# A change to a kernel

A Trainium2 kernel in Tile. Each change is traced through the code before it is run; then its result is given, and at the end why.

## The inputs

From the reference program:

~~~python
kernel_name = 'mk_decoder_postln_d4_seqx_r8_1b4884'
~~~

The reference program's inputs, by name, type and shape:

~~~text
x: float32 [128, 64, 128]
ctx_1024: float32 [128, 64, 128]
mask_BxS2_ik0: int32 [128, 64]
mask_Bx1xSxS2_bk0: bool [128, 1, 64, 64]
L0_attn_gate_w: float32 [128, 8]
L0_attn_gate_b: float32 [8]
L0_attn_w1: float32 [8, 128, 512]
L0_attn_b1: float32 [8, 512]
L0_attn_w2: float32 [8, 512, 128]
L0_attn_b2: float32 [8, 128]
L0_xattn_Wq: float32 [128, 128]
L0_xattn_bq: float32 [128]
L0_xattn_Wk: float32 [128, 128]
L0_xattn_bk: float32 [128]
L0_xattn_Wv: float32 [128, 128]
L0_xattn_bv: float32 [128]
L0_ffn_W1: float32 [512, 128]
L0_ffn_b1: float32 [512]
L0_ffn_W2: float32 [128, 512]
L0_ffn_b2: float32 [128]
L1_attn_Wq: float32 [128, 128]
L1_attn_Wk: float32 [128, 128]
L1_attn_Wv: float32 [128, 128]
L1_attn_Wo: float32 [128, 128]
L1_attn_lambda_q1: float32 [8]
L1_attn_lambda_k1: float32 [8]
L1_attn_lambda_q2: float32 [8]
L1_attn_lambda_k2: float32 [8]
L1_xattn_W_q: float32 [128, 128]
L1_xattn_W_k: float32 [128, 128]
L1_xattn_W_v: float32 [128, 128]
L1_xattn_b_v: float32 [128]
L1_xattn_W_o: float32 [128, 128]
L1_xattn_b_o: float32 [128]
L1_ffn_router_w: float32 [32, 128]
L1_ffn_router_b: float32 [32]
L1_ffn_weights1: float32 [32, 128, 32]
L1_ffn_bias1: float32 [32, 32]
L1_ffn_weights2: float32 [32, 32, 128]
L1_ffn_bias2: float32 [32, 128]
L2_attn_Wq: float32 [128, 128]
L2_attn_Wk: float32 [64, 128]
L2_attn_Wv: float32 [64, 128]
L2_attn_Wo: float32 [128, 128]
L2_attn_bo: float32 [128]
L2_xattn_q_w: float32 [128, 128]
L2_xattn_q_b: float32 [128]
L2_xattn_k_w: float32 [128, 128]
L2_xattn_k_b: float32 [128]
L2_xattn_v_w: float32 [128, 128]
L2_xattn_v_b: float32 [128]
L2_ffn_dw_kernel: float32 [128, 1, 3]
L2_ffn_dw_bias: float32 [128]
L2_ffn_pw_w: float32 [128, 128]
L2_ffn_pw_b: float32 [128]
L2_ffn_router_w: float32 [8, 128]
L2_ffn_router_b: float32 [8]
L2_ffn_expert_w: float32 [8, 128, 128]
L2_ffn_expert_b: float32 [8, 128]
L2_ffn_out_w: float32 [128, 128]
L2_ffn_out_b: float32 [128]
L2_ffn_norm_w: float32 [128]
L2_ffn_ff_down_w: float32 [32, 128]
L2_ffn_ff_down_b: float32 [32]
L2_ffn_ff_up_w: float32 [128, 32]
L2_ffn_ff_up_b: float32 [128]
L3_attn_W_qkva: float32 [384, 128]
L3_attn_gamma: float32 [128]
L3_xattn_Wq: float32 [128, 128]
L3_xattn_bq: float32 [128]
L3_xattn_Wk: float32 [128, 128]
L3_xattn_bk: float32 [128]
L3_xattn_Wv: float32 [128, 128]
L3_xattn_bv: float32 [128]
L3_xattn_Wo: float32 [128, 128]
L3_xattn_bo: float32 [128]
L3_ffn_wg: float32 [128, 8]
L3_ffn_W1: float32 [8, 128, 512]
L3_ffn_b1: float32 [8, 512]
L3_ffn_W2: float32 [8, 512, 128]
L3_ffn_b2: float32 [8, 128]
~~~

## The kernel

This version passes the check below. Parts that the changes do not touch are left out, as marked.

~~~python
import math
from contextlib import ExitStack, nullcontext
import numpy as np
import concourse.bass as bass
import concourse.tile as tile
from concourse import mybir
from concourse.masks import make_identity
from concourse._compat import with_exitstack
F32 = mybir.dt.float32
BF16 = mybir.dt.bfloat16
I32 = mybir.dt.int32
U8 = mybir.dt.uint8
AF = mybir.ActivationFunctionType
ALU = mybir.AluOpType
AX = mybir.AxisListType
PSUM = bass.MemoryType.PSUM
DRAM = bass.MemoryType.DRAM
P = 128
B, S, D = 128, 64, 128
NTOK = B * S
TPC = 4
CT = TPC * P
BPC = CT // S
NC = NTOK // CT
H, HD = 16, 8
FF, FK = 512, 4
E8, E32 = 8, 32
CAP = int(NTOK / E8 * 1.25) + 1
TMAX = 40
GR = 256
MOE_BATCHES = [range(0, 3), range(3, 8), range(8, 16)]
SWITCH_BATCHES = [range(0, 10), range(10, 16)]
LAMBDA_INIT = 0.8 - 0.6 * math.exp(-0.3 * 1)
LN_EPS = 1e-5
NEG = -1e30
SELBIG = float(2.0**100)
RSQRT_SEED = 1597463007.0
SPACES = {
# ... lines 39 to 42 left out
LAYER_WEIGHTS = ["l0x", "l0f", "l1a", "l1x", "l1f", "l2a", "l2x", "l2f", "l3a", "l3x"]
def _rope_tables():
    f32 = np.float32
    inv = (1.0 / 10000.0 ** (np.arange(0, HD, 2, dtype=f32) / f32(HD))).astype(f32)
    pos = np.arange(S, dtype=f32)
    freqs = np.repeat(pos[:, None] * inv[None, :], 2, axis=-1)
    sv = ((np.arange(0, HD, 2, dtype=f32) + f32(0.4 * HD)) / f32(1.4 * HD)).astype(f32)
    power = (pos - S // 2) / f32(512.0)
    sc = (sv[None, :] ** power[:, None]).astype(f32)
    sc = np.concatenate([sc, sc], axis=-1)
    c, s = np.cos(freqs), np.sin(freqs)
    rows = [np.tile(t.T, (H, 1)) for t in (c * sc, s * sc, c * (1.0 / sc), s * (1.0 / sc))]
    return np.stack(rows, 1).astype(f32)
def _constants():
# ... lines 57 to 61 left out
    hmask = (p[:, None] // HD % 4 == np.arange(4)[None]).astype(f32)
    vm2 = (par[:, None] == np.arange(2)[None]).astype(f32)
    rev8 = np.broadcast_to(E8 - np.arange(E8), (P, E8)).astype(f32)
    rev32 = np.broadcast_to(E32 - np.arange(E32), (P, E32)).astype(f32)
    iota = np.broadcast_to(np.arange(P), (P, P)).astype(f32)
    token = (P * np.arange(NTOK // P)[None] + p[:, None]).astype(f32)
    out["small"] = np.concatenate([hmask, vm2, rev8, rev32, iota, token], 1)
    g, r = p // 32, p % 32
    at = r[:, None] + 32 * np.arange(2)[None]
# ... lines 71 to 77 left out
    one = (r[:, None] == np.arange(32)[None]).astype(f32)
# ... lines 79 to 92 left out
_SMALL = {}
_o = 0
for _n, _w in (("hmask", 4), ("vm2", 2), ("rev8", 8), ("rev32", 32), ("iota", P), ("token", NTOK // P)):
    _SMALL[_n] = (_o, _o + _w)
    _o += _w
def _square(w):
    return w.reshape(P, -1, P)
def _tall(w):
    return w.reshape(-1, P, P).transpose(1, 0, 2)
_WEIGHTS = {
# ... lines 103 to 114 left out
    "l2f": lambda i: [
# ... lines 116 to 118 left out
        np.tile(i["L2_ffn_ff_up_w"].T, (4, 1))[:, None, :],
# ... lines 120 to 123 left out
_NBLOCKS = {"l0x": 3, "l0f": 8, "l1a": 6, "l1x": 4, "l1f": 16, "l2a": 4, "l2x": 3, "l2f": 11, "l3a": 3, "l3x": 4}
_COLS = [
# ... lines 126 to 135 left out
    ("downb", 1, lambda i: np.tile(i["L2_ffn_ff_down_b"], 4)[:, None]),
# ... lines 137 to 146 left out
_ROWS = [
# ... lines 148 to 161 left out
_ROW_WIDTH = {"gateb": 8, "l1frb": 32, "l2frb": 8, "lam": 32}
def _spans(names_widths):
    at, o = {}, 0
    for n, w in names_widths:
        at[n] = (o, o + w)
        o += w
    return at, o
_COL_AT, _NCOL = _spans([(n, w) for n, w, _ in _COLS])
_ROW_AT, _NROW = _spans([(n, _ROW_WIDTH.get(n, P)) for n, _ in _ROWS])
# ... lines 171 to 189 left out
def tile_decoder(ctx: ExitStack, tc: tile.TileContext, a, out):
    nc = tc.nc
    const = ctx.enter_context(tc.tile_pool(name="const", bufs=1))
    slots = ctx.enter_context(tc.tile_pool(name="slots", bufs=1))
    space = ctx.enter_context(tc.tile_pool(name="space", bufs=2))
    sm = ctx.enter_context(tc.tile_pool(name="sm", bufs=2))
    psA = ctx.enter_context(tc.tile_pool(name="psA", bufs=5, space=PSUM))
    psB = ctx.enter_context(tc.tile_pool(name="psB", bufs=3, space=PSUM))
    dram = ctx.enter_context(tc.tile_pool(name="dram", bufs=1, space=DRAM))
    mm = nc.tensor.matmul
    V, A, G = nc.vector, nc.scalar, nc.gpsimd
# ... lines 201 to 203 left out
    def resident(name, shape, src, eng=None):
        t = const.tile(shape, F32, tag=name, name=name)
        (eng or nc.sync).dma_start(out=t, in_=src)
        return t
    def work(tag, shape=(P, 512), name=None, dt=F32):
        width, bufs = SPACES[tag]
        t = space.tile([P, width], F32, tag=tag, name=name or tag, bufs=bufs)
        n = math.prod(shape[1:])
        t = t if dt == F32 else t.bitcast(dt)
        t = t[: shape[0], :n]
        if len(shape) > 2:
            ax = "abcd"[: len(shape) - 1]
            t = t.rearrange(f"p ({' '.join(ax)}) -> p {' '.join(ax)}", **dict(zip(ax[1:], shape[2:])))
        return t
    X = [const.tile([P, TPC, D], F32, tag=f"x{c}", name=f"x{c}") for c in range(NC)]
# ... lines 219 to 222 left out
    def slot(n, shape, name):
        return slots.tile(list(shape), F32, tag=f"slot{n}", name=name)
# ... lines 225 to 228 left out
    W = {}
    def load_weights(n):
        if 0 < n < 11:
            name = LAYER_WEIGHTS[n - 1]
            parts = []
            for o in range(0, _NBLOCKS[name], 8):
                k = min(8, _NBLOCKS[name] - o)
                parts.append(work("wts", (P, k, P), f"w_{name}{o}"))
                nc.sync.dma_start(out=parts[-1], in_=a["w_" + name][:, o : o + k, :])
            W[n] = parts[0] if len(parts) == 1 else parts
    def table(name, shape, src):
        t = work("tab", shape, name)
        nc.sync.dma_start(out=t, in_=src)
        return t
    def col(n):
        return cols[:, _COL_AT[n][0] : _COL_AT[n][1]]
    def row(n):
        return rows[:, _ROW_AT[n][0] : _ROW_AT[n][1]]
    def sc(n):
        return small[:, _SMALL[n][0] : _SMALL[n][1]]
    ident = const.tile([P, P], F32, tag="ident", name="ident")
    make_identity(nc, ident)
    def bank(name):
        return psB.tile([P, 512], F32, tag="m", name=name)
    def wide(name):
        return psA.tile([P, 512], F32, tag="s", name=name)
    def transposed(src, name, bias=None, scale=None, pad=False):
        ps = bank(f"{name}_ps")
        for t in range(TPC):
            nc.tensor.transpose(ps[:, t * P : (t + 1) * P], src[:, t, :], ident)
        dst = work(name)
        if bias is not None:
            A.activation(dst, ps, AF.Identity, bias=bias)
        elif scale is not None:
            A.activation(dst, ps, AF.Identity, scale=scale)
        else:
            A.copy(dst, ps)
        return dst
    def rsqrt(v, n, name):
        y = sm.tile([P, n], F32, tag=f"rsy{n}", name=f"{name}_y")
        u = sm.tile([P, n], F32, tag=f"rsu{n}", name=f"{name}_u", bufs=1)
        b = sm.tile([P, n], I32, tag=f"rsb{n}", name=f"{name}_b", bufs=1)
        V.tensor_single_scalar(b, v.bitcast(I32), 1, ALU.logical_shift_right)
        V.tensor_scalar(y.bitcast(I32), b, -1.0, RSQRT_SEED, ALU.mult, ALU.add)
        for _ in range(3):
            V.tensor_tensor(u, y, y, ALU.mult)
            V.scalar_tensor_tensor(u, u, -0.5, v, ALU.mult, ALU.mult)
            V.scalar_tensor_tensor(y, u, 1.5, y, ALU.add, ALU.mult)
        return y
    def ln_stats(r, v):
        st = sm.tile([P, TPC, 6], F32, tag="lnst", name="lnst")
        mv = sm.tile([P, TPC, 2], F32, tag="lnmv", name="lnmv")
        for t in range(TPC):
            V.bn_stats(st[:, t, :], r[:, t, :])
        for t in range(TPC):
            V.bn_aggr(mv[:, t, :], st[:, t, :])
        V.tensor_scalar(v, mv[:, :, 1], LN_EPS, None, ALU.add)
        return mv
    def ln_apply(c, r, mv, y, store=False, on_act=False):
        if on_act:
            s = sm.tile([P, TPC], F32, tag="lns", name="lns")
            V.scalar_tensor_tensor(s, mv[:, :, 0], -1.0, y, ALU.mult, ALU.mult)
        for t in range(TPC):
            if on_act:
                A.activation(X[c][:, t, :], r[:, t, :], AF.Identity, bias=s[:, t : t + 1], scale=y[:, t : t + 1])
            else:
                G.tensor_scalar(X[c][:, t, :], r[:, t, :], mv[:, t, 0:1], y[:, t : t + 1], ALU.subtract, ALU.mult)
        if store:
            nc.sync.dma_start(out=out_v[c], in_=X[c])
    def layernorm(c, r, store=False, on_act=False):
        v = sm.tile([P, TPC], F32, tag="lnv", name="lnv")
        mv = ln_stats(r, v)
        ln_apply(c, r, mv, rsqrt(v, TPC, "ln"), store, on_act)
    def with_bias(c, name):
        xb = work("r", (P, TPC, D), "xb")
        G.tensor_tensor(xb, X[c], row(name)[:, None, :].to_broadcast([P, TPC, D]), ALU.add)
        return xb
    def added(c, y, base=None):
        r = work("r", (P, TPC, D)) if base is None else base
        V.tensor_tensor(r, y.rearrange("p (t d) -> p t d", t=TPC), X[c] if base is None else base, ALU.add)
        return r
    def add_norm(c, y, base=None):
        layernorm(c, added(c, y, base))
    def pipelined(items, first, second):
        state = None
        for i in items:
            new = first(i)
            if state is not None:
                second(*state)
            state = (i, new)
        second(*state)
    def first_of(l, n, revn, shape, name, s=None, oh=None):
        m = sm.tile([P, TMAX, 1], F32, tag="fo_m", name=f"{name}_m")[:, : shape[1]]
        full = [*shape, n]
        V.tensor_reduce(m[:, :, 0], l, AX.X, ALU.max)
        if s is None:
            s = sm.tile(full, F32, tag=f"fo_s{shape[1]}_{n}", name=f"{name}_s")
            oh = sm.tile(full, F32, tag=f"fo_o{shape[1]}_{n}", name=f"{name}_o", bufs=4)
        V.tensor_tensor(s, l, m.to_broadcast(full), ALU.is_equal)
        V.tensor_tensor(s, s, sc(revn)[:, None, :].to_broadcast(full), ALU.mult)
        k = sm.tile([P, TMAX, 1], F32, tag="fo_k", name=f"{name}_k")[:, : shape[1]]
        V.tensor_reduce(k[:, :, 0], s, AX.X, ALU.max)
        V.tensor_tensor(oh, s, k.to_broadcast(full), ALU.is_equal)
        return oh, m
    def logits(srcT, w, n, bias, name, l=None):
        ps = bank(f"{name}_ps")
        for t in range(TPC):
            mm(ps[:, t * n : (t + 1) * n], srcT[:, t * P : (t + 1) * P], w, start=True, stop=True)
        if l is None:
            l = sm.tile([P, TPC, n], F32, tag=f"lg{n}", name=name)
        v = ps[:, : TPC * n].rearrange("p (t e) -> p t e", t=TPC)
        V.tensor_tensor(l, v, bias[:, None, :].to_broadcast([P, TPC, n]), ALU.add)
        return l
    def top2(R, n):
        full = [P, n, E8]
        l, s, o1, o2, w = (R[:, k] for k in range(5))
        _, m1 = first_of(l, E8, "rev8", [P, n], "t21", s, o1)
        V.scalar_tensor_tensor(l, o1, NEG, l, ALU.mult, ALU.add)
        _, m2 = first_of(l, E8, "rev8", [P, n], "t22", s, o2)
        d = sm.tile([P, n, 1], F32, tag="t2d", name="t2d")
        V.tensor_tensor(d, m1, m2, ALU.subtract)
        A.activation(d, d, AF.Tanh, scale=0.5)
        V.tensor_tensor(w, o1, o2, ALU.add)
        V.tensor_tensor(s, o1, o2, ALU.subtract)
        V.tensor_tensor(s, s, d.to_broadcast(full), ALU.mult)
        V.tensor_tensor(w, w, s, ALU.add)
        V.tensor_scalar(w, w, 0.5, None, ALU.mult)
        return w
    class Sorted:
        def __init__(s, which, top, batches, src, wg, bias, act, cap=None, store=False):
            s.which, s.top, s.batches, s.src, s.wg, s.bias, s.act, s.cap, s.store = which, top, batches, src, wg, bias, act, cap, store
            s.at, s.loaded, s.done, s.carry = {}, {}, set(), None
            s.rout = [dram.tile([s.count(b) * GR, D], F32, tag=f"{which}_rout{b}", name=f"{which}_rout{b}") for b in range(len(batches))]
            s.items = [(b, g) for b in range(len(batches)) for g in range(s.count(b))]
            s.n, s.last, s.yo_ins = 0, None, None
        def count(s, b):
            return (s.top * len(s.batches[b]) * CT + E8 * (GR - 1)) // GR
        def plan_steps(s, b):
            return 4 + len(s.batches[b]) * (1 + s.top)
        def plan(s, b):
            cs, K = s.batches[b], s.top
            T, G_ = len(cs) * TPC, s.count(b)
            full = [P, T, E8]
            per = 1024 // (T * E8)
            R = [work("tab", (P, per, T * E8), f"plan{n}") for n in range(2)]
            LG, sc_, o1, ahead, ts, x, *more = (R[k // per][:, k % per].rearrange("p (t e) -> p t e", t=T) for k in range(2 * per))
            o2, oh = more[:2] if K == 2 else (None, o1)
            def gate(i, xT):
                ps = bank("lg_ps")
                for t in range(TPC):
                    mm(ps[:, t * E8 : (t + 1) * E8], xT[:, t * P : (t + 1) * P], col(s.wg), start=True, stop=True)
                to, l = LG[:, i * TPC : (i + 1) * TPC], ps[:, : TPC * E8].rearrange("p (t e) -> p t e", t=TPC)
                if s.bias:
                    V.tensor_tensor(to, l, row(s.bias)[:, None, :].to_broadcast([P, TPC, E8]), ALU.add)
                else:
                    V.tensor_copy(to, l)
# ... lines 385 to 393 left out
            share = sm.tile([P, 2, TMAX], F32, tag=f"plw{b}", name="plw", bufs=1)[:, :K, :T]
            _, m1 = first_of(LG, E8, "rev8", [P, T], "p1", sc_, o1)
            if K == 2:
                V.scalar_tensor_tensor(LG, o1, NEG, LG, ALU.mult, ALU.add)
                _, m2 = first_of(LG, E8, "rev8", [P, T], "p2", sc_, o2)
                d = sm.tile([P, TMAX], F32, tag="pld", name="pld", bufs=1)[:, :T]
                V.tensor_tensor(d, m1[:, :, 0], m2[:, :, 0], ALU.subtract)
                A.activation(share[:, 0], d, AF.Sigmoid)
                A.activation(share[:, 1], d, AF.Sigmoid, scale=-1.0)
                V.tensor_tensor(oh, o1, o2, ALU.add)
            else:
                V.tensor_tensor(x, LG, m1.to_broadcast(full), ALU.subtract)
                A.activation(x, x, AF.Exp)
                V.tensor_reduce(share[:, 0], x, AX.X, ALU.add)
                V.reciprocal(share[:, 0], share[:, 0])
# ... lines 409 to 418 left out
            n = sm.tile([P, 3, E8], F32, tag="pln", name="pln")
            ni = sm.tile([P, E8], I32, tag="plni", name="plni")
# ... lines 421 to 424 left out
            V.tensor_tensor_scan(n[:, 1], ones[:, :E8], n[:, 0], 0.0, ALU.mult, ALU.add)
            V.tensor_tensor(n[:, 2], n[:, 1], n[:, 0], ALU.subtract)
            V.tensor_scalar(n[:, 2], n[:, 2], float(GR), None, ALU.mult)
            if s.cap:
                carry = sm.tile([P, E8], F32, tag="plr", name="plr")
                if s.carry is None:
                    V.tensor_copy(carry, ahead[:, T - 1, :])
                else:
                    V.tensor_tensor(carry, ahead[:, T - 1, :], s.carry, ALU.add)
            V.tensor_tensor(ahead, ahead, ts, ALU.subtract)
            V.tensor_tensor(ahead, ahead, inn[:, : T * E8].rearrange("p (t e) -> p t e", t=T), ALU.add)
            pos = sm.tile([P, 2, TMAX], F32, tag="plp", name="plp", bufs=1)[:, :K, :T]
# ... lines 437 to 446 left out
            where = sm.tile([P, 2, TMAX], I32, tag=f"pli{b}", name="pli", bufs=1)[:, :K, :T]
# ... lines 448 to 451 left out
            hl = sm.tile([P, 2, 2, TMAX], I32, tag="plhi", name="plhi", bufs=1)[:, :, :K, :T]
            hf = sm.tile([P, 2, 2, TMAX], F32, tag="plhf", name="plhf", bufs=1)[:, :, :K, :T]
# ... lines 454 to 457 left out
            V.tensor_tensor(
                cmp, n[:, 1][:, None, :].to_broadcast([P, G_, E8]), sc("iota")[:, :G_, None].to_broadcast([P, G_, E8]), ALU.is_le
            )
            gf = sm.tile([P, 40], F32, tag="plg", name="plg", bufs=1)[:, :G_]
            whose = sm.tile([P, 40], I32, tag=f"plh{b}", name="plh", bufs=1)[:, :G_]
# ... lines 463 to 467 left out
            tf = sm.tile([P, 80], F32, tag="pltf", name="pltf", bufs=1)[:, :nb]
            def place(one, first):
                ps = bank("tok_ps")[:, :nb]
                for t in range(TPC):
                    mm(ps, one[:, t, 0, :], one[:, t, 1, :nb], start=(t == 0), stop=(t == TPC - 1))
                if first:
                    V.tensor_copy(tf, ps)
                else:
                    V.tensor_tensor(tf, tf, ps, ALU.add)
            behind = None
            for i in range(len(cs)):
                for k in range(K):
                    one = work("wts", (P, TPC, 2, P), "one")
                    for t in range(TPC):
                        n_ = i * TPC + t
                        V.tensor_scalar(one[:, t, 0, :], sc("iota"), hf[:, 1, k, n_ : n_ + 1], None, ALU.is_equal)
                        tok = sc("token")[:, s.first(b) + n_ : s.first(b) + n_ + 1]
                        V.tensor_scalar(one[:, t, 1, :nb], sc("iota")[:, :nb], hf[:, 0, k, n_ : n_ + 1], tok, ALU.is_equal, ALU.mult)
                    if behind is not None:
                        place(behind, (i, k) == (0, 1) or (K == 1 and i == 1))
# ... lines 488 to 490 left out
            tokens = sm.tile([P, 80], I32, tag=f"plt{b}", name="plt", bufs=1)[:, :nb]
# ... lines 492 to 494 left out
        def first(s, b):
            return s.batches[b][0] * TPC if s.src is not None and len(s.src) == 1 else 0
# ... lines 497 to 517 left out
        def hidden(s, n):
# ... lines 519 to 525 left out
            for k in range(0, FK, 2):
                ps = wide("h_ps")
                for j in range(2):
                    mm(ps[:, j * GR : (j + 1) * GR], w1[:, (k + j) * P : (k + j + 1) * P], ebT, start=True, stop=True)
                for j in range(2):
                    s.act_ins = A.activation(hT[:, k + j, :], ps[:, j * GR : (j + 1) * GR], s.act, bias=v[:, k + j : k + j + 1])
            return hT
        def output(s, n, hT):
            b, g = s.items[n]
            _, w2, v, _ = s.loaded.pop(n)
            y = bank("y")
            for i in range(2):
                for k in range(FK):
                    mm(y[:, i * P : (i + 1) * P], hT[:, k, i * P : (i + 1) * P], w2[:, k, :], start=(k == 0), stop=(k == FK - 1))
            yo = work("o", (P, 2, D), "yo")
            s.yo_ins = V.tensor_tensor(yo, y[:, :GR].rearrange("p (i d) -> p i d", i=2), v[:, FK:][:, None, :].to_broadcast([P, 2, D]), ALU.add)
            nc.sync.dma_start(out=s.rout[b][g * GR : (g + 1) * GR, :].rearrange("(i p) d -> p i d", p=P), in_=yo)
        def finish(s, b):
            where, share, _, _ = s.at[b]
            K, rows_ = s.top, s.count(b) * GR
            for i, c in enumerate(s.batches[b]):
# ... lines 547 to 562 left out
                v = sm.tile([P, TPC], F32, tag="lnv", name="lnv")
# ... lines 564 to 567 left out
                s.done.add(c)
                yield
        def all_groups(s):
            nb = len(s.batches)
            for n in range(2):
                s.fetch(n)
            for b in range(nb):
                aside = []
                if b + 1 < nb:
                    aside.append([s.plan(b + 1), s.plan_steps(b + 1), 0])
                if b > 0:
                    aside.append([s.finish(b - 1), (TPC + 3) * len(s.batches[b - 1]), 0])
                total = s.count(b)
                for g in range(total):
                    if s.n + 2 < len(s.items):
                        s.fetch(s.n + 2)
                    hT = s.hidden(s.n)
                    if s.last:
                        s.output(*s.last)
                    s.last = (s.n, hT)
                    s.n += 1
                    with ExitStack() as behind:
                        for i in (s.gather, s.act_ins, s.yo_ins):
                            behind.enter_context(tc.issue_after(i.ins) if i else nullcontext())
                        for x in aside:
                            while x[2] < -(-x[1] * (g + 1) * 12 // (total * 11)):
                                next(x[0], None)
                                x[2] += 1
                for x in aside:
                    for _ in x[0]:
                        pass
            s.output(*s.last)
    moe = Sorted("l0", 2, MOE_BATCHES, [a["x"]], "gatew", "gateb", AF.Gelu_apprx_tanh)
    moe_end = moe.finish(len(MOE_BATCHES) - 1)
    def moe_top2():
        for _ in moe.plan(0):
            pass
        moe.all_groups()
    def moe_done(c):
        for _ in range(TPC + 3):
            next(moe_end, None)
        while c not in moe.done:
            next(moe_end)
    CTX = [None] * NC
    def load_context():
        for g in range(0, NC, 8):
            t = work("h", (P, 8 * TPC, D), "cin")
            for c in range(8):
                nc.sync.dma_start(out=t[:, c * TPC : (c + 1) * TPC, :], in_=c_in[g + c])
            for c in range(8):
                ps = bank("ctx_ps")
                for k in range(TPC):
                    nc.tensor.transpose(ps[:, k * P : (k + 1) * P], t[:, c * TPC + k, :], ident)
                CTX[g + c] = slot(g + c, (P, 512), f"ctx{g + c}")
                (A.copy if c % 2 else V.tensor_copy)(CTX[g + c], ps)
    def projected(w, srcT, name, bias=None):
        ps = bank(f"{name}_ps")
        mm(ps, w, srcT, start=True, stop=True)
        t = work(name)
        if bias is None:
            A.copy(t, ps)
        else:
            A.activation(t, ps, AF.Identity, bias=bias)
        return t
    def xattn_single():
        w = W[1]
        scale = 1.0 / math.sqrt(D)
        def scores(c):
            moe_done(c)
            xT = transposed(X[c], "xT")
            qT = projected(w[:, 0, :], xT, "qT", col("l0xbq"))
            kT = projected(w[:, 1, :], CTX[c], "kT", col("l0xbk"))
            xb = with_bias(c, "l0xbv")
            s = psA.tile([P, TPC, S], F32, tag="s", name="s1_ps")
            for p in range(TPC):
                for j in range(2):
                    b = slice((2 * p + j) * S, (2 * p + j + 1) * S)
                    mm(s[j * S : (j + 1) * S, p, :], qT[:, b], kT[:, b], start=True, stop=True)
            v = bank("v1_ps")
            for f in range(2):
                for j in range(2):
                    for i in range(2):
                        b = 4 * f + 2 * i + j
                        mm(v[i * S : (i + 1) * S, (2 * f + j) * D : (2 * f + j + 1) * D], CTX[c][:, b * S : (b + 1) * S], w[:, 2, :], start=True, stop=True)
            vz = work("e", (P, 4, 2, D), "vz")
            for i in range(2):
                V.tensor_scalar(vz[:, :, i, :], v.rearrange("p (n d) -> p n d", n=4), sc("vm2")[:, i : i + 1], None, ALU.mult)
            m = sm.tile([P, TPC, 1], F32, tag="m1", name="m1")
            V.tensor_reduce(m[:, :, 0], s, AX.X, ALU.max)
            e = work("tmp", (P, TPC, S), "e1")
            V.tensor_tensor(e, s, m.to_broadcast([P, TPC, S]), ALU.subtract)
            A.activation(e, e, AF.Exp, scale=scale)
            den = sm.tile([P, TPC], F32, tag="den1", name="den1")
            V.tensor_reduce(den, e, AX.X, ALU.add)
            V.reciprocal(den, den)
            return e, vz, den, xb
        def values(c, state):
            e, vz, den, xb = state
            ps = bank("p1_ps")
            for f in range(2):
                nc.tensor.transpose(ps[:, f * P : (f + 1) * P], e[:, 2 * f : 2 * f + 2, :].rearrange("p n k -> p (n k)"), ident)
            pT = work("t1", (P, 2, P), "p1T")
            A.copy(pT, ps[:, : 2 * P].rearrange("p (f q) -> p f q", f=2))
            y = bank("y")
            for f in range(2):
                for j in range(2):
                    mm(
                        y[j * S : (j + 1) * S, f * 256 : (f + 1) * 256],
                        pT[:, f, j * S : (j + 1) * S],
                        vz[:, 2 * f + j].rearrange("p i d -> p (i d)"),
                        start=True, stop=True,
                    )
            for t in range(TPC):
                V.scalar_tensor_tensor(xb[:, t, :], y[:, t * P : (t + 1) * P], den[:, t : t + 1], xb[:, t, :], ALU.mult, ALU.add)
            layernorm(c, xb, on_act=True)
        pipelined(range(NC), scores, values)
    def ffn_ternary():
        w = W[2]
        wt = work("tab", (P, 2, FK, P), "tern")
        for n in range(2):
            src = w[:, 4 * n : 4 * n + 4, :].rearrange("p k m -> p (k m)")
            t = work("tmp", (P, 512), "absw")
            s = sm.tile([P, 1], F32, tag="terns", name="terns")
            A.activation(t, src, AF.Abs)
            V.tensor_reduce(s, t, AX.X, ALU.add)
            ps = bank("tern_ps")
            mm(ps[:, 0:1], sq[:, 2, :], s, start=True, stop=True)
            V.tensor_scalar(s, ps[:, 0:1], 1.0 / (D * FF), 1e-8, ALU.mult, ALU.max)
            V.reciprocal(s, s)
            df = wt[:, n].rearrange("p k m -> p (k m)")
            V.tensor_scalar(df, src, s, None, ALU.mult)
            V.tensor_scalar(df, df, -1.0, 1.0, ALU.max, ALU.min)
            V.tensor_scalar(df, df, 12582912.0, None, ALU.add)
            V.tensor_scalar(df, df, 12582912.0, None, ALU.subtract)
            V.tensor_tensor(df, df, src, ALU.subtract)
            V.tensor_tensor(df, df, src, ALU.add)
        def hidden(c):
            xT = transposed(X[c], "xT")
            xb = with_bias(c, "l0fb2")
            hT = work("h", (P, FK, 512), "hT")
            for k in range(0, FK, 2):
                ps = [wide("h_ps") for _ in range(2)]
                for j in range(2):
                    mm(ps[j], wt[:, 0, k + j, :], xT, start=True, stop=True)
                for j in range(2):
                    A.activation(hT[:, k + j, :], ps[j], AF.Gelu, bias=col("l0fb1")[:, k + j : k + j + 1])
            return hT, xb
        def output(c, state):
            hT, xb = state
            y = bank("y")
            for t in range(TPC):
                for k in range(FK):
                    mm(y[:, t * P : (t + 1) * P], hT[:, k, t * P : (t + 1) * P], wt[:, 1, k, :], start=(k == 0), stop=(k == FK - 1))
            add_norm(c, y, xb)
        pipelined(range(NC), hidden, output)
    half = const.tile([P, 816], BF16, tag="half", name="half")
# ... lines 724 to 727 left out
    identh = const.tile([P, P], BF16, tag="identh", name="identh")
    V.tensor_copy(identh, ident)
    VX = [const.tile([P, BPC * 8 * 34], F32, tag=f"vx{n}", name=f"vx{n}") for n in range(2)]
    def rows32(t, g):
        return t[32 * g : 32 * g + 32]
    def mha(prepare, wv, finish, mask=None, diff=False):
        dh = 16 if diff else 8
        wide_v = 2 * dh + 2
        scale = 1.0 / math.sqrt(HD)
        st = {}
        vxs = [v[:, : BPC * 8 * wide_v].rearrange("p (b n w) -> p b n w", b=BPC, n=8) for v in VX]
        for v in vxs:
            G.memset(v, 0.0)
            for i in range(2):
                G.tensor_copy(v[:, :, :, 2 * dh + i], sc("vm2")[:, i : i + 1, None].to_broadcast([P, BPC, 8]))
        def expanded(x, n, eb):
            for h in range(4):
                mine = sc("hmask")[:, h : h + 1]
                dst = eb[:, n, h, :]
                if h < 2:
                    A.activation(dst, x, AF.Identity, scale=mine)
                else:
                    (G if h == 2 else V).tensor_scalar(dst, x, mine, None, ALU.mult)
        def load(c):
            st[c] = {}
            st[c]["steps"] = prepare(c, st[c])
        def project(c):
            s = st[c]
            s["eb"] = work("h", (P, 2, 4, 512), "eb")
            for n in range(2):
                x = s["steps"](n)
                s["qk"[n]] = x
                expanded(x, n, s["eb"])
        def project_v(c):
# ... lines 762 to 772 left out
            for n, v in enumerate(ps):
                for i in range(2):
                    q = slice(i * S, (i + 1) * S)
                    dst, src_ = vx[q, n * nb : (n + 1) * nb, :, i * dh : (i + 1) * dh], v[q].rearrange("p (b n d) -> p b n d", b=nb, n=8)
                    if diff and i:
                        A.activation(dst, src_, AF.Identity, scale=nlam[q])
                    else:
                        A.copy(dst, src_)
        def scores(c, hf):
            s = st[c]
            if hf == 0:
                s["m"] = sm.tile([P, 4, TPC, 4], F32, tag="m64", name="m64")
            ps = [wide(f"s{g}_ps") for g in range(4)]
            more = mask is not None
            for u in range(2):
                for j in range(2):
                    b = slice((4 * hf + 2 * u + j) * S, (4 * hf + 2 * u + j + 1) * S)
                    for g in range(4):
                        mm(
# ... lines 792 to 803 left out
        def split_maxima(c):
            s = st[c]
            m = s["m"].rearrange("p g t h -> p g (t h)")
            hl = s["hl"] = sm.tile([P, 4, 2, 16], BF16, tag="hl", name="hl")
            V.tensor_copy(hl[:, :, 0, :], m)
            V.tensor_tensor(hl[:, :, 1, :], m, hl[:, :, 0, :], ALU.subtract)
        def maxima(c):
            s = st[c]
            ps = bank("mT_ps").bitcast(BF16)[:, :P]
            nc.tensor.transpose(ps, s["hl"].rearrange("p g n t -> p (g n t)"), identh)
            s["mT"] = sm.tile([P, P], BF16, tag="mT", name="mT")
            return V.tensor_copy(s["mT"], ps).ins
        def weights(c, hf):
            s = st[c]
            ps = [wide(f"t{g}_ps") for g in range(4)]
            for u in range(2):
                for j in range(2):
                    b = slice((4 * hf + 2 * u + j) * S, (4 * hf + 2 * u + j + 1) * S)
                    for i in range(2):
                        for g in range(4):
# ... lines 824 to 841 left out
            for g in range(4):
                A.activation(e[:, g, :], ps[g], AF.Exp, scale=scale)
            s["e"] = s.get("e", []) + [e]
        def values(c, hf):
            s = st[c]
            if hf == 0:
                s["o"] = work("o", (P, TPC, D))
                s["tmp"] = work("ye", (P, 2, 8, 2, 16), "dtmp") if diff else None
            e, o, vx = s["e"][hf], s["o"], vxs[c % 2]
            ev = e.rearrange("p g (u a j q) -> p g u a j q", u=2, a=2, j=2)
            n_t = 1 if diff else 2
            for u0 in range(0, 2, n_t):
                ps = bank("av_ps")
                av = ps[:, : n_t * 8 * wide_v].rearrange("p (n w) -> p n w", w=wide_v)
                for u in range(u0, u0 + n_t):
                    for n in range(8):
                        for j in range(2):
                            mm(
                                av[j * S : (j + 1) * S, 8 * (u - u0) + n, :], ev[:, n // 2, u, n % 2, j, :],
                                vx[:, 2 * (2 * hf + u) + j, n, :], start=True, stop=True,
                            )
                rc = sm.tile([P, 8 * n_t, 2], F32, tag=f"rc{n_t}", name="rc")
                V.reciprocal(rc, av[:, :, 2 * dh :])
                src = av[:, :, : 2 * dh].rearrange("p n (i d) -> p n i d", i=2)
                t = 2 * hf + u0
                if diff:
                    d = s["tmp"][:, u0]
                    V.tensor_tensor(d, src, rc[:, :, :, None].to_broadcast([P, 8, 2, dh]), ALU.mult)
                    G.tensor_tensor(o[:, t, :].rearrange("p (n d) -> p n d", n=8), d[:, :, 0, :], d[:, :, 1, :], ALU.add)
                else:
                    dst = o[:, t : t + 2, :].rearrange("p t (n i d) -> p (t n) i d", n=8, i=2)
                    V.tensor_tensor(dst, src, rc[:, :, :, None].to_broadcast([P, 16, 2, dh]), ALU.mult)
        nlam = lam_neg() if diff else None
        on, late = range(NC), ()
# ... lines 876 to 904 left out
        for _ in late:
            pass
    def out_projected(c, o, wo, bv=None, base=None, after=None):
        oT = transposed(o, "oT", bias=bv)
        xb = base() if base else None
        yield
        y = bank("y")
        for t in range(TPC):
            mm(y[:, t * P : (t + 1) * P], oT[:, t * P : (t + 1) * P], wo, start=True, stop=True)
        r = added(c, y, xb)
        yield
        layernorm(c, r)
        if after:
            after(c)
    def lam_neg():
        t = sm.tile([P, 2, HD], F32, tag="lamt", name="lamt")
        s = const.tile([P, 2], F32, tag="lams", name="lams")
        l = row("lam").rearrange("p (s n d) -> p s n d", s=2, n=2)
        V.tensor_tensor(t, l[:, 0], l[:, 1], ALU.mult)
        V.tensor_reduce(s, t, AX.X, ALU.add)
        A.activation(s, s, AF.Exp)
        n = const.tile([P, 1], F32, tag="nlam", name="nlam")
        V.tensor_tensor(n, s[:, 1:2], s[:, 0:1], ALU.subtract)
        V.tensor_scalar(n, n, -LAMBDA_INIT, None, ALU.add)
        return n
    def attn_diff():
# ... lines 931 to 936 left out
        def rotated(xT, n):
            name = "qk"[n] + "T"
            full = [P, BPC, S]
            t = []
            for k, wk in enumerate((w[:, n, :], rot[:, n, :])):
                ps = bank(f"{name}_ps{k}")
                mm(ps, wk, xT, start=True, stop=True)
                d = work("tmp" if k else name, full, f"{name}{k}")
                V.tensor_tensor(d, ps.rearrange("p (b s) -> p b s", b=BPC), rope[:, 2 * n + k, None, :].to_broadcast(full), ALU.mult)
                t.append(d)
            G.tensor_tensor(t[0], t[0], t[1], ALU.add)
            return t[0].rearrange("p b s -> p (b s)")
        def prepare(c, s):
            xT = s["src"] = transposed(X[c], "xT")
            return lambda n: rotated(xT, n)
        rs = {}
        def finish(c, s_):
# ... lines 954 to 956 left out
            v = sm.tile([P, TPC * 9], F32, tag="ms36", name="ms36")
# ... lines 958 to 975 left out
    def cross(w, bq, bk):
        def prepare(c, s):
            xT = transposed(X[c], "xT")
            s["src"] = CTX[c]
            return lambda n: (
                projected(w[:, 1, :], CTX[c], "kT", None if bk is None else col(bk)) if n
                else projected(w[:, 0, :], xT, "qT", None if bq is None else col(bq))
            )
        return prepare
    def everywhere(keys, other=False):
        def add(c, hf, s, t):
            for h in range(2):
                rows = idh[:, h, :]
                for x in range(2):
                    for g in range(4):
                        q = slice(x * S, (x + 1) * S)
                        if s:
                            k = rows32(keys, g)[:, h]
# ... lines 994 to 1005 left out
    def xattn_causal():
        w = W[4]
        mha(
            cross(w, None, None), w[:, 2, :],
            lambda c, s: out_projected(c, s["o"], w[:, 3, :], bv=col("l1xbv"), base=lambda: with_bias(c, "l1xbo")),
            mask=everywhere(half[:, 128:256].rearrange("p (n h k) -> p n h k", n=2, h=1)),
        )
    def attn_alibi():
        w = W[6]
        def prepare(c, s):
            xT = s["src"] = transposed(X[c], "xT")
            return lambda n: projected(w[:, n, :], xT, "qk"[n] + "T")
        mha(
            prepare, w[:, 2, :],
            lambda c, s: out_projected(c, s["o"], w[:, 3, :], base=lambda: with_bias(c, "l2abo")),
            mask=everywhere(half[:, 256:768].rearrange("p (n h k) -> p n h k", n=2, h=4), other=True),
        )
# ... lines 1023 to 1028 left out
        one = work("tab", (P, 32, S // 2), "oneb").bitcast(BF16).rearrange("p a b -> p (a b)").rearrange("p (r k) -> p r k", r=32)
# ... lines 1030 to 1049 left out
        def finish(c, s):
            r = with_bias(c, "l2xbv")
            G.tensor_tensor(r, s["o"], r, ALU.add)
            yield
            yield
            layernorm(c, r)
# ... lines 1056 to 1061 left out
        def prepare(c, s):
            m = work("t1", (P, BPC, 2, S // 4), "mu").bitcast(U8).rearrange("p b n k -> p (b n k)").rearrange("p (b n k) -> p b n k", b=BPC, n=2)
            for g in range(4):
                nc.sync.dma_start(out=m[32 * g : 32 * g + 32], in_=rows_of[c])
            then = begin(c, s)
            def step(n):
                if n == 0:
                    f = work("ye", (P, BPC, 2, S // 2), "mf").bitcast(BF16).rearrange("p b n k -> p (b n k)")
                    f = store[c] = f.rearrange("p (b n k) -> p b n k", b=BPC, n=2)
                    V.tensor_scalar(f, m, 0.0, NEG, ALU.is_equal, ALU.mult)
                return then(n)
            return step
# ... lines 1074 to 1099 left out
    def ffn_routed():
# ... lines 1101 to 1108 left out
        def choose(c):
            xT = transposed(X[c], "xT")
            full = (P, TPC, E32)
            l = logits(xT, col("l1fr"), E32, row("l1frb"), "lg32", work("t1", full, "lg32"))
            oh, _ = first_of(l, E32, "rev32", [P, TPC], "rt", work("tmp", full, "rt_s"), work("o", full, "rt_o"))
            o = work("oT", (P, TPC, 4, E32), "oh4")
            V.tensor_copy(o, oh[:, :, None, :].to_broadcast([P, TPC, 4, E32]))
            st[c] = xT, o
        def spread(c):
            xT, o = st[c]
            ps = bank("oh_ps")
            for t in range(TPC):
                nc.tensor.transpose(ps[:, t * P : (t + 1) * P], o[:, t].rearrange("p g e -> p (g e)"), ident)
            ohT = work("qT", name="ohT")
            A.copy(ohT, ps)
            ohm = work("kT", name="ohm", dt=BF16)
            V.tensor_scalar(ohm, ps, -1.0, None, ALU.add)
            st[c] = xT, ohT, ohm
        def hidden(c):
            xT, _, ohm = st[c]
            hT = work("h", (P, 8, 512), "hT8")
            for n in range(2):
                ps = [wide("h_ps") for _ in range(4)]
                for j in range(4):
                    mm(ps[j], w[0][:, 4 * n + j, :], xT, start=True, stop=False)
                for j in range(4):
                    mm(ps[j], rows32(sel, j)[:, n, :], rows32(ohm, j), start=False, stop=True)
                for j in range(4):
                    k = 4 * n + j
                    A.activation(hT[:, k, :], ps[j], AF.Relu, bias=col("l1fb1")[:, k : k + 1])
            return hT
        def output(c, hT):
            ohT = st.pop(c)[1]
            y = bank("y")
            for t in range(TPC):
                q = slice(t * P, (t + 1) * P)
                for k in range(8):
                    mm(y[:, q], hT[:, k, q], w[1][:, k, :], start=(k == 0), stop=False)
                mm(y[:, q], ohT[:E32, q], b2[:E32], start=False, stop=True)
            r = work("r", (P, TPC, D))
            rf = r.rearrange("p t d -> p (t d)")
            V.scalar_tensor_tensor(rf, y, 0.0, X[c].rearrange("p t d -> p (t d)"), ALU.max, ALU.add)
            layernorm(c, r)
# ... lines 1152 to 1160 left out
    def ffn_conv():
# ... lines 1162 to 1164 left out
        S_ = [dict() for _ in range(turns)]
# ... lines 1166 to 1169 left out
        for k in range(3):
            A.activation(wk[:, k, :], w[0][:, 0, :], AF.Identity, scale=col("dw")[:, k : k + 1])
        ps = bank("pb_ps")
        mm(ps[:, 0:1], w[0][:, 0, :], col("dwb"), start=True, stop=True)
        pb = sm.tile([P, 1], F32, tag="pb", name="pb", bufs=1)
# ... lines 1175 to 1181 left out
        rows3 = sm.tile([P, 3], F32, tag="rows3", name="rows3", bufs=1)
        V.tensor_tensor(rows3, ident[:, 0:3], ident[:, 32:35], ALU.add)
        for k in range(3):
# ... lines 1185 to 1189 left out
            if k < 2:
                V.tensor_tensor(b32, b32, part, ALU.subtract)
        def begin(i):
            s = S_[i]
            xp = []
            for n in pair:
# ... lines 1196 to 1199 left out
                G.memset(x[:, :, 0:2], 0.0)
                A.copy(x[:, :, 2:], ps.rearrange("p (b s) -> p b s", b=BPC))
                xp.append(x)
                yield
            box = work("h", (P, 8, 512), "box")
            s["x1T"], s["sum"], s["sumT"] = ([box[:, 2 * k + n] for n in pair] for k in range(3))
            for n in pair:
# ... lines 1207 to 1209 left out
                u = box[:, 6 + n].rearrange("p (b s) -> p b s", b=BPC)
                A.activation(u, ps.rearrange("p (b s) -> p b s", b=BPC), AF.Silu, bias=pb)
                G.tensor_tensor(s["x1T"][n].rearrange("p (b s) -> p b s", b=BPC), xp[n][:, :, 2:], u, ALU.add)
                yield
            R = work("t1", (P, 5, 2 * TPC, E8), "route")
# ... lines 1215 to 1220 left out
        def units(i, n, t):
            s = S_[i]
            y = ring[count[0] % 4]
            count[0] += 1
            ps = [wide("ye_ps") for _ in range(2)]
            for k in range(2):
                for e in range(4):
# ... lines 1228 to 1237 left out
        def end(i):
            s = S_[i]
            for n in pair:
                ps = bank("sT_ps")
                for t in range(TPC):
                    nc.tensor.transpose(ps[:, t * P : (t + 1) * P], s["sum"][n][:, t * P : (t + 1) * P], ident)
                A.copy(s["sumT"][n], ps)
                yield
            v = sm.tile([P, 2, 2, TPC], F32, tag="cv", name="cv")
            acc = []
            for n in pair:
                z = bank("z")
                for t in range(TPC):
                    q = slice(t * P, (t + 1) * P)
                    mm(z[:, q], s["x1T"][n][:, q], ident, start=True, stop=False)
                    mm(z[:, q], s["sumT"][n][:, q], w[1][:, 1, :], start=False, stop=True)
# ... lines 1254 to 1276 left out
            g = work("xT", (64, 512), "g32")
            A.activation(g, ps[:64, :], AF.Gelu, bias=col("downb")[:64])
            yield
            us = [bank("u") for _ in pair]
            for t in range(TPC):
                q = slice(t * P, (t + 1) * P)
                for n in pair:
                    mm(us[n][:, q], rows32(g, n)[:, q], rows32(w[1], n)[:, 2, :], start=True, stop=True)
# ... lines 1285 to 1288 left out
        def norm(v, i, s):
            if s is None:
                G.memset(v[:, 1], 1.0)
            else:
                mv = [ln_stats(s["r"][n], v[:, 1, n]) for n in pair]
            y = rsqrt(v.rearrange("p a n t -> p (a n t)"), 4 * TPC, "rms").rearrange("p (a n t) -> p a n t", a=2, n=2)
            if s is not None:
                for n in pair:
                    ln_apply(2 * i + n, s["r"][n], mv[n], y[:, 1, n])
            return y
        def take(it, n=1):
            for _ in range(n):
                next(it, None)
# ... lines 1302 to 1329 left out
        for _ in end(turns - 1):
            pass
        v = sm.tile([P, 2, 2, TPC], F32, tag="cv", name="cv")
# ... lines 1333 to 1335 left out
    def attn_scan():
        w = W[9]
        xs, hs, rs = {}, {}, {}
        def project(c):
            xT = transposed(xs.pop(c), "xT", scale=col("gamma"))
            q = bank("q_ps")
            mm(q, w[:, 0, :], xT, start=True, stop=True)
# ... lines 1343 to 1351 left out
        def recalled(c):
            h = hs.pop(c)
            y = bank("y")
            for t in range(TPC):
                q = slice(t * P, (t + 1) * P)
                nc.tensor.transpose(y[:, q], h[:, q], ident)
            r = rs[c] = work("r", (P, TPC, D))
            V.tensor_tensor(r, y.rearrange("p (t d) -> p t d", t=TPC), X[c], ALU.add)
        def squares(c):
            s = xs[c] = work("tmp", (P, TPC, D), "sq")
            A.activation(s, X[c], AF.Square)
        squares(0)
        for i in range(NC + 3):
            v = sm.tile([P, 2, TPC], F32, tag="lnv2", name="lnv2")
# ... lines 1366 to 1390 left out
    XD = [dram.tile([len(cs) * CT, D], F32, tag=f"xd{b}", name=f"xd{b}") for b, cs in enumerate(SWITCH_BATCHES)]
    switch = Sorted("l3", 1, SWITCH_BATCHES, XD, "wg", None, AF.Gelu, cap=CAP, store=True)
    switch_begin = switch.plan(0)
    def kept(c):
        for b, cs in enumerate(SWITCH_BATCHES):
            if c in cs:
                dst = XD[b][(c - cs[0]) * CT : (c - cs[0] + 1) * CT, :].rearrange("(t p) d -> p t d", p=P)
                nc.sync.dma_start(out=dst, in_=X[c])
        for _ in range(0 if c < 2 else 1 if c - 2 in SWITCH_BATCHES[0] else 4):
            next(switch_begin, None)
    def ffn_switch():
        for _ in switch_begin:
            pass
        switch.all_groups()
        for _ in switch.finish(len(SWITCH_BATCHES) - 1):
            pass
# ... lines 1407 to 1417 left out
def kernel(**inputs):
# ... lines 1419 to 1422 left out
    aps = {
        n[3:-5]: nc.dram_tensor(n, v.shape, mybir.dt.from_np(v.dtype), kind="ExternalInput").ap() for n, v in arrays.items()
    }
    out = nc.dram_tensor("out_0_dram", (NTOK, D), F32, kind="ExternalOutput").ap()
# ... lines 1427 to 1431 left out
~~~

## The check

Each version is built for the chip and then run in the instruction-level simulator with its race detector on. The run must end, and the outputs must be finite and agree with the reference within bounds. A version can fail by a data race, a semaphore race, a deadlock, NaN or inf, wrong values, a read of memory that it has not written, or a refusal by the build. The simulator fills memory that was never written with NaN and refuses most reads of bytes that still belong to an earlier tile. Tile gives a tile its slot at its first write; tiles of one tag take their slots in the order in which the code first writes them, while other ready work may be reordered; a deadlock over slots is found when the kernel is built.

## Change 1, to the kernel above

~~~diff
--- before.py
+++ after.py
@@ -604,7 +604,7 @@
             pass
         moe.all_groups()
     def moe_done(c):
-        for _ in range(TPC + 3):
+        for _ in range(TPC + 1):
             next(moe_end, None)
         while c not in moe.done:
             next(moe_end)
@@ -649,20 +649,20 @@
                     for i in range(2):
                         b = 4 * f + 2 * i + j
                         mm(v[i * S : (i + 1) * S, (2 * f + j) * D : (2 * f + j + 1) * D], CTX[c][:, b * S : (b + 1) * S], w[:, 2, :], start=True, stop=True)
-            vz = work("e", (P, 4, 2, D), "vz")
-            for i in range(2):
-                V.tensor_scalar(vz[:, :, i, :], v.rearrange("p (n d) -> p n d", n=4), sc("vm2")[:, i : i + 1], None, ALU.mult)
+            vs = work("e", (P, 4, D), "v1")
+            A.copy(vs, v.rearrange("p (n d) -> p n d", n=4))
             m = sm.tile([P, TPC, 1], F32, tag="m1", name="m1")
             V.tensor_reduce(m[:, :, 0], s, AX.X, ALU.max)
+            V.tensor_scalar(m, m, -scale, None, ALU.mult)
             e = work("tmp", (P, TPC, S), "e1")
-            V.tensor_tensor(e, s, m.to_broadcast([P, TPC, S]), ALU.subtract)
-            A.activation(e, e, AF.Exp, scale=scale)
+            for p in range(TPC):
+                A.activation(e[:, p, :], s[:, p, :], AF.Exp, scale=scale, bias=m[:, p, :])
             den = sm.tile([P, TPC], F32, tag="den1", name="den1")
             V.tensor_reduce(den, e, AX.X, ALU.add)
             V.reciprocal(den, den)
-            return e, vz, den, xb
+            return e, vs, den, xb
         def values(c, state):
-            e, vz, den, xb = state
+            e, vs, den, xb = state
             ps = bank("p1_ps")
             for f in range(2):
                 nc.tensor.transpose(ps[:, f * P : (f + 1) * P], e[:, 2 * f : 2 * f + 2, :].rearrange("p n k -> p (n k)"), ident)
@@ -671,12 +671,12 @@
             y = bank("y")
             for f in range(2):
                 for j in range(2):
-                    mm(
-                        y[j * S : (j + 1) * S, f * 256 : (f + 1) * 256],
-                        pT[:, f, j * S : (j + 1) * S],
-                        vz[:, 2 * f + j].rearrange("p i d -> p (i d)"),
-                        start=True, stop=True,
-                    )
+                    for i in range(2):
+                        half_ = slice(i * S, (i + 1) * S)
+                        mm(
+                            y[j * S : (j + 1) * S, (2 * f + i) * D : (2 * f + i + 1) * D],
+                            pT[half_, f, j * S : (j + 1) * S], vs[half_, 2 * f + j, :], start=True, stop=True,
+                        )
             for t in range(TPC):
                 V.scalar_tensor_tensor(xb[:, t, :], y[:, t * P : (t + 1) * P], den[:, t : t + 1], xb[:, t, :], ALU.mult, ALU.add)
             layernorm(c, xb, on_act=True)
~~~

### Trace

1. The hunks in order:
   - `moe_done`: `range(TPC + 3)` becomes `range(TPC + 1)`, so 7 forced steps of `moe_end` become 5.
   - `scores`, first part: `vz` (tag `e`, 4×2×128 = 1024 columns, two masked writes on V) becomes `vs` (tag `e`, 4×128 = 512 columns, one `A.copy` from bank `v1_ps`).
   - `scores`, second part: `m` is multiplied by `-scale` in place. The subtract and single Exp become four Exp activations reading PSUM `s[:, p, :]` with bias `m[:, p, :]`.
   - The returned state carries `vs` in place of `vz`.
   - `values`: four matmuls with K = 128 and N = 256 become eight with K = 64 and N = 128. They read partitions 0..63 or 64..127 of `pT` and `vs` and write the single bank `y`.

2. `moe_done`: can a chunk be used before it is finished? The last batch is chunks 8..15. At c = 0 five steps run and `while c not in moe.done` adds none, because chunks 0..7 were finished inside `all_groups`. At c = 8, 45 steps have been asked for. At c = 15, the total is 80, against 8×7 = 56 if each chunk takes the 7 steps used by `all_groups`. Whatever the count, `while c not in moe.done: next(moe_end)` runs until the chunk is done, and `s.done.add(c)` stands before the yield. Chunk readiness is therefore kept.

3. The shorter stride can leave a finish chunk half done while `scores(c)` takes `r` or other tags. Would that close a slot cycle? At c = 0 it stops after step 5 of chunk 8 and resumes at c = 1. Meanwhile `xb` of c is written and `values(c-1)` frees the earlier `xb`. On the printed lines, the release of `xb(c-1)` needs only `e`, `vs`, `den` and bank `y`, none of which comes from the unfinished chunk. The body of `finish` and the `SPACES` entries are left out, so its tiles cannot be counted. No printed line shows a cycle.

4. Tag `e`: `work` allocates the full `width` of the tag and takes `t[: shape[0], :n]`. Previously n was 1024, now it is 512, so it fits. Every element of `vs` has a writer: the copy covers 4×128 columns on 128 partitions. Is its source complete? `v` is written for j, i and f by partitions i*64..i*64+63 and columns (2f+j)*128..+127, so all four column blocks are written on both halves. The source is fully written before the copy, which Tile orders by the data dependence.

5. Exp arithmetic: before, exp(scale·(s − max)); now exp(scale·s + m), with m = −scale·max. The Trainium skill's "ScalarE: Activation LUTs" gives func(scale·in + bias), with the bias allowed as a per-partition [128,1] operand. `m[:, p, :]` is [P, 1] in SBUF and `s[:, p, :]` is [P, 64] in PSUM, which ScalarE may read. For p = 0 and p = 3 the row maximum gives exponent about 0, so there is no overflow. All four slices of `e` are written before `tensor_reduce(den, e, ...)`. `scale` is the Python float 1/sqrt(128), visible in the closure. V reads and A reads of the `s` bank are on two engines, and Tile serialises same-bank access by different engines.

6. `values`, algebra: `vm2` selects the partition half i (the definition of `par` is left out, but it has two classes used as block halves). The old product for output block i summed over all 128 rows with the other half zero. The new one sums rows i*64..i*64+63. For f = 0, j = 0, i = 0: `y[0:64, 0:128]`, `pT[0:64, 0, 0:64]`, `vs[0:64, 0, :]`. For f = 0, j = 1, i = 1: `y[64:128, 128:256]`, `pT[64:128, 0, 64:128]`, `vs[64:128, 1, :]`. For the last, f = 1, j = 1, i = 1: `y[64:128, 384:512]` and `vs[64:128, 3, :]`. The old columns f*256 + i*128 match (2f+i)*128. Both operands share start partition 0 or 64, which is a legal row position. The values agree if the writes land.

7. Flags: each of the eight has `start=True, stop=True` and disjoint output. A later `first_mm` clears only bits of the bank and quadrants, not data, and nothing accumulates into `y`. No partial sum is lost.

8. Placement in the array: which row tiles write which bank? `y = bank("y")` is [P, 512] F32 = 2048 bytes per partition, exactly one bank. Issue order for f = 0:
   - #1: j=0, i=0, row tile at 0, partitions 0..63, columns 0..127
   - #2: j=0, i=1, row tile at 64, partitions 0..63, columns 128..255
   - #3: j=1, i=0, row tile at 0, partitions 64..127, columns 0..127
   - #4: j=1, i=1, row tile at 64, partitions 64..127, columns 128..255

   For f = 1 the pattern repeats in columns 256..511 of the same bank. #1 and #2 use different row tiles and the same quadrants 0 and 1 of one bank.

9. Does TensorE queue order separate #1 from #2? The Trainium skill's "TensorE: Matmul & The Clock Gate" says matmuls complete in program order, yet matmuls on distinct row groups run concurrently, starting about 4 ns apart. Program order thus does not make #1's writes end before #2's begin. The Trainium skill's "PSUM — Partial Sum Buffer" says different row tiles may not access the same bank at once and software must synchronise them. It measured `PSUM_COLLISION` for such pairs in one bank × quadrant at four or more fp32 columns. Disjoint columns do not help; here each has 128.

10. Is there any wait between #1 and #2? Both read `pT` and `vs`, which are ready before #1, and both write `y`, whose slot is taken at #1. No other engine's result lies between them. Tile leaves two TensorE instructions with queue order only, which does not cover row tiles. The old code had all 128 rows in every matmul, so no pair of separate row tiles existed. The printed row-tiled sites differ too: `us[n]` with `rows32(g, n)` and `ps[j]` with `rows32(sel, j)` give each row position its own bank.

11. Neighbours: the transposes before `values` write `p1_ps` with all rows. `V.scalar_tensor_tensor` reads `y` after all eight matmuls, and Tile orders that. Neither separates the eight among themselves.

12. Weighing: the step count, Exp rewrite, `vs` tile and product algebra hold on the printed lines. The fault expected first is the unordered pair i=0 / i=1 from row tiles 0 and 64 into the one bank of `y`, met in the first `values(0, ...)` and on every chunk. A slot cycle from the shorter `moe_done` stride remains a weaker possibility, resting on unseen lines. The forecast is a PSUM bank conflict reported as a race.

Verdict before the run: it fails with a data race (chance of passing: 14 in 100).

### Result

The version failed with a data race.

~~~text
PsumBankConflict: PSUM bank conflict (core 0): PE WRITE(y_5636) and the earlier PE WRITE(y_5636) both use PSUM bank 5, partitions 0-31, and nothing orders them: the earlier instruction is PE instruction #1563 and engine PE is only synchronized with PE instructions through #1554. PSUM collision: two Tensor Engine matmuls from different row tiles (stationary operands at SBUF partitions 0 and 64, tiling mode 64x64) write the same PSUM bank quadrant (partitions 0-63 and 0-63) without ordering. The PE array runs different row tiles of one tiling mode concurrently; on trn2 this is NRT error 1004 (PSUM_COLLISION) at 4 or more fp32 columns per matmul and silently wrong sums at 1-2 columns.
Prior Instruction I-5637 :  PE Matmult wait:S[Activation_49]>=420 out=[dt.float32@y_5636_set:[[512, 64], [1, 128]]] in=[dt.float32@v1_5509_set:[[2048, 64], [1, 128]], dt.float32@p1T_5634_set:[[320, 64], [1, 64]]] start_tensor_calc=True stop_tensor_calc=True tile_size=(64, 64) tile_position=(0, 0) 
Current Instruction I-5638 :  PE Matmult out=[dt.float32@y_5636_set+128:[[512, 64], [1, 128]]] in=[dt.float32@v1_5509_set+131072:[[2048, 64], [1, 128]], dt.float32@p1T_5634_set+20480:[[320, 64], [1, 64]]] start_tensor_calc=True stop_tensor_calc=True tile_size=(64, 64) tile_position=(64, 0) 
~~~

## Trying a fix

Steps 8 and 9 found this. I-5637 and I-5638 are the i=0 and i=1 matmuls at `tile_position` (64, 0)'s two row positions, 0 and 64, both into `y_5636`, bank 5. Each row position needs its own bank; queue order cannot separate them.

~~~diff
--- before.py
+++ after.py
@@ -669,5 +669,5 @@
             pT = work("t1", (P, 2, P), "p1T")
             A.copy(pT, ps[:, : 2 * P].rearrange("p (f q) -> p f q", f=2))
-            y = bank("y")
+            ys = [bank("y") for _ in range(2)]
             for f in range(2):
                 for j in range(2):
@@ -675,9 +675,9 @@
                         half_ = slice(i * S, (i + 1) * S)
                         mm(
-                            y[j * S : (j + 1) * S, (2 * f + i) * D : (2 * f + i + 1) * D],
+                            ys[i][j * S : (j + 1) * S, f * D : (f + 1) * D],
                             pT[half_, f, j * S : (j + 1) * S], vs[half_, 2 * f + j, :], start=True, stop=True,
                         )
             for t in range(TPC):
-                V.scalar_tensor_tensor(xb[:, t, :], y[:, t * P : (t + 1) * P], den[:, t : t + 1], xb[:, t, :], ALU.mult, ALU.add)
+                V.scalar_tensor_tensor(xb[:, t, :], ys[t % 2][:, t // 2 * P : (t // 2 + 1) * P], den[:, t : t + 1], xb[:, t, :], ALU.mult, ALU.add)
             layernorm(c, xb, on_act=True)
         pipelined(range(NC), scores, values)
~~~

Bank `ys[0]` takes only row position 0 and `ys[1]` only 64; within one, j=0 and j=1 write different quadrants. Token block t = 2f+i is read from `ys[t % 2]`, column block t // 2, so every column read is written. `psB` has 3 banks and `ys` holds two, whose readers need no further bank, so a slot cycle is unlikely. The failing version already got past the build. Wrong values hidden by the early stop remain the smaller risk. Chance of passing: 90 in 100.

The patched version passed the check.

The pass confirms that one bank per row position removes the conflict, and that 2 of 3 `psB` banks held at once closes no slot cycle; it was not run on a chip. The patch cures the fault without adding order. It gives up one more `psB` bank per chunk. The cause's "at `tile_position` (64, 0)'s two row positions" is wrong: I-5637 is at (0, 0), and only I-5638 is at (64, 0). The printed lines show no other place to mend.

## Why change 1 failed

The deciding rule comes from the PSUM page that step 9 cites: different row tiles may not write one bank × quadrant at the same time, and software must order them. Before the change each product in `values` used all 128 rows of `pT` and `vz`, so it had no second row tile to collide with. A chip would be harmed: that page measured error 1004 at four or more fp32 columns, and here there are 128.

The trace in hindsight. The forecast was right. Steps 8 to 10 decided it, and they hold. The message confirms exactly the pair #1 and #2, the first in the issue order.

Recounted: 45 and 80 steps for `moe_done`, against 56; bank `y` at 2048 bytes; the columns of all listed matmuls. One sentence of step 3 is false: the release of `xb(c-1)` needs more than `e`, `vs`, `den` and bank `y`. `values` also takes the bank `p1_ps` and `pT` (tag `t1`), and `layernorm` takes small tiles, among them tag `lnv`, which the printed part of `finish` takes too. Step 11 places the transposes into `p1_ps` before `values`; they stand inside it, ahead of its eight matmuls, and its conclusion is not touched.

Step 3 rested on the left-out body of `finish` and `SPACES`. The patched version keeps `range(TPC + 1)`, the Exp rewrite and `vs`, and it passes, so none of them fails the check there. The slot cycle named as the weaker fault is absent from the patched version.

To carry over. When a full-height matmul is split along K into partition halves, list for each piece the row tile (operand start partition) and the output's bank and quadrants. Two row tiles of one tiling mode in one bank × quadrant need separate banks, or a wait or an explicit drain between them, even with disjoint columns.
